# A change to a kernel

A Trainium2 kernel in raw Bass. Each change is traced through the code before it is run; then its result is given, and at the end why.

## The inputs

From the reference program:

~~~python
kernel_name = 'mk_adj_resnorm_d2_adj_r2_983db1'
~~~

The reference program's inputs, by name, type and shape:

~~~text
x: float32 [4096, 64]
adj: float32 [4096, 4096]
L0_gnn_relationship_features: float32 [4096, 64]
L0_gnn_W_obj: float32 [64, 64]
L0_gnn_b_obj: float32 [64]
L0_gnn_W_nobj: float32 [64, 64]
L0_gnn_b_nobj: float32 [64]
L0_gnn_W_rel: float32 [64, 64]
L0_gnn_b_rel: float32 [64]
L0_gnn_W_skip: float32 [64, 64]
L0_gnn_b_skip: float32 [64]
L0_gnn_Wa_w: float32 [128, 1]
L0_gnn_Wa_b: float32 [1]
L1_gnn_weight: float32 [64, 64]
L1_gnn_bias: float32 [64]
~~~

## The kernel

This version passes the check below.

~~~python
from contextlib import ExitStack
import concourse.bass as bass
from concourse import mybir
from concourse.alu_op_type import AluOpType as ALU
N, D, P = 4096, 64, 128
TILES = N // P
GT = 4
GROUPS = TILES // GT
QB = 8
UNITS = TILES // QB
QC = QB * P
ZC = 512
GW = GT * P
PAIRS = GROUPS // 2
PT = 2 * GT
RING = 4
LEAD = RING - 1
BT = 4
BATCHES = TILES // BT
MAX_NEIGH = 100
EPS = 1e-5
STEP = 128.0
OWN = 16384.0
SHIFT = 2.0 ** (127 - MAX_NEIGH)
ON = 2.0
WCOLS = 2 * D + 2
def build(nc, x, adj, rel, W_obj, b_obj, W_nobj, b_nobj, W_rel, b_rel, W_skip, b_skip, Wa_w, Wa_b,
          W_l1, b_l1, out):
    fp32, bf16, u16 = mybir.dt.float32, mybir.dt.bfloat16, mybir.dt.uint16
    ACT = mybir.ActivationFunctionType
    AX = mybir.AxisListType.X
    es = ExitStack()
    with es:
        def sb(name, shape, dt):
            return es.enter_context(nc.sbuf_tensor(name, shape, dt))
        def sem(name):
            return es.enter_context(nc.semaphore(name))
        packed = sb("packed", [P, GROUPS, TILES, P], u16)
        area_a = sb("area_a", [P, UNITS, GT, QC], fp32)
        stage = area_a[:, :, :, :].rearrange("p u t c -> p (u t c)").bitcast(u16).rearrange(
            "p (u a b t c) -> p u a b t c", u=UNITS, a=2, b=QB, t=GT)
        stage_bf = area_a[:, :, :, :].rearrange("p u t c -> p (u t c)").bitcast(bf16).rearrange(
            "p (u a b i) -> p u a b i", u=UNITS, a=2, b=QB)
        area_p = sb("area_p", [P, GT * QC], fp32)
        scores = area_p[:, :].rearrange("p (t c) -> p t c", t=GT)
        xr = area_p[:, :].rearrange("p (t c) -> p t c", t=TILES)
        x1 = area_p[:, 0:TILES * D].rearrange("p (t d) -> p t d", t=TILES)
        x1b = area_p[:, TILES * D:2 * TILES * D].rearrange("p (t d) -> p t d", t=TILES)
        area_y = sb("area_y", [P, TILES, D], fp32)
        base = sb("base", [P, TILES, D], fp32)
        parts = sb("parts", [P, TILES, 3 * D], bf16)
        y_parts = parts[:, 0:2 * GT, :].rearrange("p (h t) d -> p h t d", h=2)
        z_now = parts[:, 2 * GT:2 * GT + 6, :].rearrange("p t d -> p (t d)")[:, 0:2 * GW].rearrange("p (h i) -> p h i", h=2)
        area_z = sb("area_z", [P, 2, N], bf16)
        z_cols, z_rows = area_z[:, 0, :], area_z[:, 1, :]
        weights = area_z[:, 0, 0:2 * RING * GW].bitcast(u16).rearrange("p (a s i) -> p a s i", a=2, s=RING)
        weights_bf = area_z[:, 0, 0:2 * RING * GW].rearrange("p (a s i) -> p a s i", a=2, s=RING)
        x1t = area_z[0:D, 1, 0:2 * 2 * GW].bitcast(fp32).rearrange("p (h i) -> p h i", h=2)
        xrt = sb("xrt", [P, 2, GW], fp32)
        tmp_a = xrt[:, 0, :].rearrange("p (t d) -> p t d", t=QB)
        tmp_b = xrt[:, 1, :].rearrange("p (t d) -> p t d", t=QB)
        supp = sb("supp", [P, 2, BT, D], fp32)
        rest = sb("rest", [P, BT, D], fp32)
        rest_y = sb("rest_y", [P, GT, D], fp32)
        identf = sb("identf", [P, P], fp32)
        ident = sb("ident", [P, GT, P], bf16)
        upto = sb("upto", [P, P], bf16)
        beyond = sb("beyond", [P, P], bf16)
        w_all = sb("w_all", [P, WCOLS], fp32)
        w_agg = sb("w_agg", [P, D], fp32)
        w_l1 = sb("w_l1", [D, D], fp32)
        bias = sb("bias", [P, 6, D], fp32)
        wab = sb("wab", [P, 1], fp32)
        floor = sb("floor", [P, 1], fp32)
        cs = sb("cs", [P, 2, TILES], fp32)
        cs_rest = sb("cs_rest", [P, 2, TILES], fp32)
        cs_parts = sb("cs_parts", [P, TILES, 18], bf16)
        top = sb("top", [P, GT, 2], fp32)
        negmax = sb("negmax", [P, TILES, UNITS], fp32)
        sums = sb("sums", [P, TILES, UNITS], fp32)
        small = sb("small", [P, 8, TILES], fp32)
        share = sb("share", [P, TILES, UNITS], fp32)
        ln = sb("ln", [P, 8, QB], fp32)
        root_warm = sb("root_warm", [P, 1], fp32)
        acc = [es.enter_context(nc.psum_tensor(f"acc{i}", [P, 512], fp32)) for i in range(4)]
        zb = [es.enter_context(nc.psum_tensor(f"zb{i}", [P, 512], fp32)) for i in range(2)]
        tb = [es.enter_context(nc.psum_tensor(f"tb{i}", [P, 512], fp32)) for i in range(2)]
        w_loaded, zeroed, zeroed_z = sem("w_loaded"), sem("zeroed"), sem("zeroed_z")
        xr_loaded = [sem(f"xr_loaded{k}") for k in range(4)]
        ident_ready, consts = sem("ident_ready"), sem("consts")
        a_loaded = [sem(f"a_loaded{q}") for q in range(UNITS)]
        xrt_ready, xrt_saved, proj_ready, proj_saved = sem("xrt_ready"), sem("xrt_saved"), sem("proj_ready"), sem("proj_saved")
        cs_ready, zt_ready = sem("cs_ready"), sem("zt_ready")
        zc_saved, zr_saved = sem("zc_saved"), sem("zr_saved")
        y_saved, y_split = sem("y_saved"), sem("y_split")
        z_ready, z_free = sem("z_ready"), sem("z_free")
        t_ready, t_free = sem("t_ready"), sem("t_free")
        unit_read = sem("unit_read")
        max_ready, p_free = sem("max_ready"), sem("p_free")
        share_in, share_out = sem("share_in"), sem("share_out")
        var_ready, std_ready = sem("var_ready"), sem("std_ready")
        x1_ready, x1t_ready, x1t_saved = sem("x1_ready"), sem("x1t_ready"), sem("x1t_saved")
        s_ready, s_saved, s_split = sem("s_ready"), sem("s_saved"), sem("s_split")
        x1b_ready = sem("x1b_ready")
        staged = sem("staged")
        v_ready, w_ready, w_used = sem("v_ready"), sem("w_ready"), sem("w_used")
        acc_free = sem("acc_free")
        out_ready, out_done = sem("out_ready"), sem("out_done")
        dve_done, pool_done = sem("dve_done"), sem("pool_done")
        passed, passed_pool = sem("passed"), sem("passed_pool")
        adj_v = adj.rearrange("(g t p) c -> p g t c", t=GT, p=P)
        x_v = x.rearrange("(t p) d -> p t d", p=P)
        r_v = rel.rearrange("(t p) d -> p t d", p=P)
        out_v = out.rearrange("(t p) d -> p t d", p=P)
        def block_t(q, t, b):
            v = area_a[:, q, t, b * P:(b + 1) * P].bitcast(bf16)
            return v.rearrange("p (c h) -> p c h", h=2)[:, :, 1]
        block = es.enter_context(nc.Block())
        @block.sync
        def _(sp):
            for k in range(4):
                rows = slice(k * QB, (k + 1) * QB)
                if k == 1:
                    sp.wait_ge(w_loaded, 16 * 13)
                sp.dma_start(xr[:, rows, 0:D], x_v[:, rows, :]).then_inc(xr_loaded[k], 16)
                sp.dma_start(xr[:, rows, D:2 * D], r_v[:, rows, :]).then_inc(xr_loaded[k], 16)
            for q in range(UNITS):
                sp.dma_start(area_a[:, q, :, :], adj_v[:, 0, :, q * QC:(q + 1) * QC]).then_inc(a_loaded[q], 16)
            with sp.Fori(1, GROUPS) as g:
                for q in range(UNITS):
                    sp.wait_ge(unit_read, g * UNITS + (q + 1 - UNITS))
                    sp.wait_ge(z_free, (g * UNITS + (q + 1 - UNITS)) * QB + 2)
                    sp.dma_start(area_a[:, q, :, :], adj_v[:, bass.ds(g, 1), :, q * QC:(q + 1) * QC].rearrange("p g t c -> p (g t) c")).then_inc(a_loaded[q], 16)
            with sp.Fori(0, PAIRS) as g:
                sp.wait_ge(out_ready, g + 2)
                sp.dma_start(out_v[:, bass.ds(g * PT, PT), :], x1b[:, bass.ds(g * PT, PT), :]).then_inc(out_done, 16)
            sp.wait_ge(out_done, 16 * PAIRS)
        @block.gpsimd
        def _(pool):
            count = [0]
            def link(ins):
                count[0] += 1
                ins.then_inc(pool_done, 1)
                pool.wait_ge(pool_done, count[0])
            def diagonal(tile, fill):
                return nc.gpsimd.affine_select(out=tile, in_=tile, compare_op=ALU.not_equal, fill=fill, base=0,
                                               pattern=[[-1, P]], channel_multiplier=1)
            link(nc.gpsimd.memset(identf[:], 0.0))
            diagonal(identf[:, :], 1.0).then_inc(ident_ready, 1)
            for t in range(GT):
                nc.gpsimd.memset(ident[:, t, :], 0.0)
            nc.gpsimd.memset(floor[:], STEP * (MAX_NEIGH + 1) - OWN)
            nc.gpsimd.memset(upto[:], -STEP / ON)
            link(nc.gpsimd.memset(beyond[:], -STEP / ON))
            for t in range(GT):
                diagonal(ident[:, t, :], 2.0 ** t)
            nc.gpsimd.affine_select(out=upto[:, :], in_=upto[:, :], compare_op=ALU.is_ge, fill=0.0, base=0,
                                    pattern=[[-1, P]], channel_multiplier=1)
            link(nc.gpsimd.affine_select(out=beyond[:, :], in_=beyond[:, :], compare_op=ALU.is_ge, fill=0.0, base=0,
                                         pattern=[[1, P]], channel_multiplier=-1))
            diagonal(upto[:, :], (OWN - STEP) / ON)
            diagonal(beyond[:, :], -OWN / ON).then_inc(consts, 1)
            nc.gpsimd.memset(area_z[:, :, :].bitcast(fp32), 0.0).then_inc(zeroed_z, 1)
            pool.wait_ge(w_loaded, 16 * 13)
            nc.gpsimd.tensor_tensor(bias[:, 5, :], bias[:, 2, :], bias[:, 3, :], ALU.add)
            start = count[0]
            def split_y(g, half, first):
                y = area_y[:, bass.ds(g * GT, GT), :]
                hi, mid, lo = (y_parts[:, half, :, k * D:(k + 1) * D] for k in range(3))
                done = g * 3 + start
                def carry():
                    pool.sem_inc(passed_pool, 1)
                pool.wait_ge(y_saved, g + 1)
                carry()
                if not first:
                    pool.wait_ge(unit_read, (g - 1) * UNITS)
                    carry()
                nc.gpsimd.tensor_copy(hi, y).then_inc(pool_done, 1)
                pool.wait_ge(pool_done, done + 1)
                carry()
                nc.gpsimd.tensor_tensor(rest_y[:, :, :], y, hi, ALU.subtract).then_inc(pool_done, 1)
                pool.wait_ge(pool_done, done + 2)
                carry()
                nc.gpsimd.tensor_copy(mid, rest_y[:, :, :]).then_inc(pool_done, 1)
                pool.wait_ge(pool_done, done + 3)
                carry()
                nc.gpsimd.tensor_tensor(lo, rest_y[:, :, :], mid, ALU.subtract).then_inc(y_split, 1)
                pool.wait_ge(y_split, g * 2 + 1)
                carry()
                if first:
                    pool.wait_ge(zr_saved, 1)
                nc.gpsimd.tensor_copy(z_now[:, half, :], z_rows[:, bass.ds(g * GW, GW)]).then_inc(y_split, 1)
            for half in range(2):
                split_y(half, half, True)
            pool.wait_ge(zr_saved, 4)
            with pool.Fori(1, PAIRS) as gp:
                for half in range(2):
                    split_y(gp * 2 + half, half, False)
            for n in range(BATCHES):
                pool.wait_ge(x1_ready, n + 1)
                rows = slice(TILES - (n + 1) * BT, TILES - n * BT)
                nc.gpsimd.tensor_tensor(x1b[:, rows, :], x1[:, rows, :], bias[:, 4:5, :].broadcast_to([P, BT, D]), ALU.add).then_inc(x1b_ready, 1)
        @block.scalar
        def _(act):
            act.dma_start(bias[:, 0, :], b_nobj.partition_broadcast(P)).then_inc(w_loaded, 16)
            act.dma_start(bias[:, 1, :], b_skip.partition_broadcast(P)).then_inc(w_loaded, 16)
            act.dma_start(bias[:, 2, :], b_obj.partition_broadcast(P)).then_inc(w_loaded, 16)
            act.dma_start(bias[:, 3, :], b_rel.partition_broadcast(P)).then_inc(w_loaded, 16)
            act.dma_start(bias[:, 4, :], b_l1.partition_broadcast(P)).then_inc(w_loaded, 16)
            act.dma_start(wab[:, :], Wa_b.partition_broadcast(P)).then_inc(w_loaded, 16)
            act.dma_start(w_agg[0:D, :], W_obj).then_inc(w_loaded, 16)
            act.dma_start(w_agg[D:P, :], W_rel).then_inc(w_loaded, 16)
            act.dma_start(w_l1[:, :], W_l1).then_inc(w_loaded, 16)
            act.wait_ge(zeroed, 1)
            act.dma_start(w_all[0:D, 0:D], W_nobj).then_inc(w_loaded, 16)
            act.dma_start(w_all[0:D, D:2 * D], W_skip).then_inc(w_loaded, 16)
            act.dma_start(w_all[0:D, 2 * D:2 * D + 1], Wa_w[0:D, :]).then_inc(w_loaded, 16)
            act.dma_start(w_all[D:P, 2 * D + 1:2 * D + 2], Wa_w[D:2 * D, :]).then_inc(w_loaded, 16)
            for k in range(GROUPS):
                act.wait_ge(xrt_ready, k + 1)
                if k >= 2:
                    act.wait_ge(proj_ready, k - 1)
                nc.scalar.activation(xrt[:, k % 2, :], tb[k % 2][:, :], ACT.Copy).then_inc(xrt_saved, 1)
            act.wait_ge(zeroed_z, 1)
            for k in range(4):
                act.wait_ge(zt_ready, 2 * k + 1)
                nc.scalar.activation(z_cols[0:6, k * QC:(k + 1) * QC], [tb, zb][k % 2][0][:, :].bitcast(bf16)[0:6, :], ACT.Copy).then_inc(zc_saved, 1)
            act.wait_ge(zc_saved, 4)
            act.wait_ge(zr_saved, 4)
            act.sem_inc(t_free, 2)
            act.sem_inc(p_free, GT)
            with act.Fori(0, PAIRS) as gp:
                for g, q in [(gp * 2 + half, q) for half in range(2) for q in range(UNITS)]:
                    def exps(t):
                        act.wait_ge(max_ready, g * (UNITS * GT) + (q * GT + t + 1))
                        nc.scalar.activation(scores[:, t, :], scores[:, t, :], ACT.Exp,
                                             bias=negmax[:, bass.ds(g * GT + t, 1), q],
                                             accum_out=sums[:, bass.ds(g * GT + t, 1), q]).then_inc(p_free, 1)
                    def save_transpose(s):
                        act.wait_ge(t_ready, g * (2 * UNITS) + (2 * q + s + 1))
                        nc.scalar.activation(
                            packed[:, bass.ds(g, 1), q * QB + s * 4:q * QB + s * 4 + 4, :].rearrange("p g b i -> p (g b i)"),
                            tb[s][:, :], ACT.Copy).then_inc(t_free, 1)
                    exps(0)
                    save_transpose(0)
                    exps(1)
                    exps(2)
                    save_transpose(1)
                    exps(3)
            act.wait_ge(share_in, 1)
            nc.scalar.activation(share[:, :, :], share[:, :, :], ACT.Exp).then_inc(share_out, 1)
            nc.scalar.activation(root_warm[:, :], floor[:, :], ACT.Sqrt, scale=-1.0)
            def std(n):
                act.wait_ge(var_ready, n + 1)
                nc.scalar.activation(ln[:, 2, 0:BT], ln[:, 1, 0:BT], ACT.Sqrt).then_inc(std_ready, 1)
            def std_pair(p):
                act.wait_ge(var_ready, p + (BATCHES + 1))
                nc.scalar.activation(ln[:, 2, :], ln[:, 1, :], ACT.Sqrt).then_inc(std_ready, 1)
            def save_x1t(n):
                act.wait_ge(x1t_ready, n + 1)
                if n >= 2:
                    act.wait_ge(s_ready, n - 1)
                nc.scalar.activation(x1t[:, n % 2, :], tb[0][0:D, :], ACT.Copy).then_inc(x1t_saved, 1)
            def save_support(n):
                act.wait_ge(s_ready, n + 1)
                if n >= 2:
                    act.wait_ge(s_split, n - 1)
                nc.scalar.activation(supp[:, n % 2, :, :].rearrange("p t d -> p (t d)"), tb[1][:, 0:BT * D], ACT.Copy, scale=SHIFT).then_inc(s_saved, 1)
                act.wait_ge(s_saved, 2 * n + 1)
                nc.scalar.activation(parts[:, TILES - (n + 1) * BT:TILES - n * BT, 0:D], supp[:, n % 2, :, :], ACT.Copy).then_inc(s_saved, 1)
            def weigh(p, b, first):
                for a in range(2):
                    n = 2 * (TILES - 1 - b) + a
                    act.wait_ge(v_ready, p * (2 * TILES) + (n + 1))
                    if not (first and n < 2 * RING):
                        act.wait_ge(w_used, p * (2 * TILES) + (n + 1 - 2 * RING))
                    nc.scalar.activation(weights[:, a, b % RING, :], zb[a][:, :], ACT.Relu, bias=floor[:, 0:1]).then_inc(w_ready, 1)
            std(0)
            save_x1t(0)
            save_support(0)
            for b in reversed(range(TILES - LEAD, TILES)):
                weigh(0, b, True)
            std(1)
            for b in reversed(range(TILES - LEAD)):
                n = BATCHES - (b + LEAD) // BT
                at = (b + LEAD) % BT
                if n < BATCHES and at == 2:
                    save_x1t(n)
                if n < BATCHES and at == 1:
                    save_support(n)
                if n + 1 < BATCHES and at == 0:
                    std(n + 1)
                weigh(0, b, True)
            with act.Fori(1, PAIRS) as p:
                for b in reversed(range(TILES)):
                    weigh(p, b, False)
                    if b == TILES - 4 - LEAD:
                        std_pair(p - 1)
            std_pair(PAIRS - 1)
        @block.vector
        def _(dve):
            count = [0]
            def link(ins):
                count[0] += 1
                ins.then_inc(dve_done, 1)
                dve.wait_ge(dve_done, count[0])
            nc.vector.memset(w_all[:], 0.0).then_inc(zeroed, 1)
            nc.vector.memset(cs_parts[:, :, 3:9], 1.0)
            dve.wait_ge(w_loaded, 16 * 13)
            for k in range(GROUPS):
                if k % 2 == 0:
                    dve.wait_ge(xr_loaded[k // 2], 32)
                    rows = slice(k * GT, (k + 2) * GT)
                    link(nc.vector.tensor_tensor(base[:, rows, :], xr[:, rows, 0:D], bias[:, 1:2, :].broadcast_to([P, 2 * GT, D]), ALU.add))
                for h in range(2):
                    dve.wait_ge(proj_ready, 2 * k + h + 1)
                    rows = slice(k * GT + 2 * h, k * GT + 2 * h + 2)
                    z = zb[h][:, 0:2 * WCOLS].rearrange("p (t c) -> p t c", t=2)
                    nc.vector.tensor_copy(cs[:, 0, rows], z[:, :, 2 * D + 1])
                    nc.vector.tensor_scalar(cs[:, 1, rows], z[:, :, 2 * D], wab[:, 0:1], None, ALU.add)
                    y = nc.vector.tensor_tensor(area_y[:, rows, :], z[:, :, 0:D], bias[:, 0:1, :].broadcast_to([P, 2, D]), ALU.add)
                    if h:
                        y.then_inc(y_saved, 1)
                    nc.vector.tensor_tensor(base[:, rows, :], z[:, :, D:2 * D], base[:, rows, :], ALU.add).then_inc(proj_saved, 1)
            dve.wait_ge(proj_saved, 2 * GROUPS)
            hi, mid, lo = (cs_parts[:, :, :].rearrange("p t (k c) -> p k t c", k=2)[:, :, :, k] for k in range(3))
            link(nc.vector.tensor_copy(hi, cs[:, :, :]))
            link(nc.vector.tensor_tensor(cs_rest[:, :, :], cs[:, :, :], hi, ALU.subtract))
            link(nc.vector.tensor_copy(mid, cs_rest[:, :, :]))
            nc.vector.tensor_tensor(lo, cs_rest[:, :, :], mid, ALU.subtract).then_inc(cs_ready, 1)
            dve.wait_ge(zeroed_z, 1)
            for k in range(4):
                dve.wait_ge(zt_ready, 2 * k + 2)
                nc.vector.tensor_copy(z_rows[0:6, k * QC:(k + 1) * QC], [tb, zb][k % 2][1][:, :].bitcast(bf16)[0:6, :]).then_inc(zr_saved, 1)
            dve.wait_ge(zc_saved, 4)
            dve.wait_ge(zr_saved, 4)
            dve.sem_inc(z_free, 2)
            def unit(g, q):
                dve.wait_ge(a_loaded[q], g * 16 + 16)
                first = g * (UNITS * QB) + q * QB
                def neg_max(t):
                    dve.wait_ge(z_free, first + (2 * t + 4))
                    nc.vector.tensor_scalar(negmax[:, bass.ds(g * GT + t, 1), q], top[:, t, 0:1], top[:, t, 1:2], -1.0,
                                            ALU.max, ALU.mult).then_inc(max_ready, 1)
                for t in range(GT):
                    dve.wait_ge(p_free, g * (UNITS * GT) + (q * GT + t + 1))
                    for h in range(2):
                        dve.wait_ge(z_ready, first + (2 * t + h + 1))
                        cols = slice(h * ZC, (h + 1) * ZC)
                        dve.sem_inc(passed, 1)
                        nc.vector.tensor_tensor_reduce(out=scores[:, t, cols], in0=area_a[:, q, t, cols], in1=zb[h][:, :],
                                                       scale=1.0, scalar=-3.0e38, op0=ALU.mult, op1=ALU.max,
                                                       accum_out=top[:, t, h:h + 1]).then_inc(z_free, 1)
                    if t:
                        neg_max(t - 1)
                neg_max(GT - 1)
            with dve.Fori(0, PAIRS) as gp:
                for half in range(2):
                    for q in range(UNITS):
                        unit(gp * 2 + half, q)
            def unpack(p, c, first, groups=(0, 1)):
                if not first:
                    dve.wait_ge(v_ready, p * (2 * TILES) + (2 * (1 - c * QB) if c else 0))
                for a in groups:
                    src = packed[:, bass.ds(p * 2 + a, 1), c * QB:(c + 1) * QB, :].rearrange("p g b i -> p (g b) i")
                    for t in range(GT):
                        last = nc.vector.tensor_scalar(stage[:, UNITS - 1 - c, a, :, t, :], src, 1 << t, 14 - t,
                                                       ALU.bitwise_and, ALU.logical_shift_left)
                if 1 in groups:
                    last.then_inc(staged, 1)
            dve.wait_ge(unit_read, GROUPS * UNITS - UNITS + 1)
            dve.wait_ge(z_free, GROUPS * UNITS * QB + 2)
            dve.wait_ge(t_free, (GROUPS - 1) * UNITS * 2 + 2)
            unpack(0, 3, True, (0,))
            dve.wait_ge(p_free, GROUPS * UNITS * GT + GT)
            dve.wait_ge(max_ready, GROUPS * UNITS * GT)
            low, total, inverse, rho = (small[:, k, :] for k in range(4))
            link(nc.vector.tensor_reduce(low, negmax[:, :, :], AX, ALU.min))
            nc.vector.tensor_tensor(share[:, :, :], low.unsqueeze(2).broadcast_to([P, TILES, UNITS]), negmax[:, :, :],
                                    ALU.subtract).then_inc(share_in, 1)
            dve.wait_ge(unit_read, GROUPS * UNITS)
            dve.wait_ge(y_split, 2 * GROUPS)
            def save_aggregate(m):
                nc.vector.tensor_tensor(area_y[:, m * QB:(m + 1) * QB, :], acc[m][:, :].rearrange("p (t d) -> p t d", t=QB),
                                        bias[:, 5:6, :].broadcast_to([P, QB, D]), ALU.add).then_inc(acc_free, 1)
            save_aggregate(3)
            dve.wait_ge(share_out, 1)
            link(nc.vector.tensor_tensor(share[:, :, :], share[:, :, :], sums[:, :, :], ALU.mult))
            link(nc.vector.tensor_reduce(total, share[:, :, :], AX, ALU.add))
            link(nc.vector.reciprocal(inverse, total))
            link(nc.vector.tensor_tensor(share[:, :, :], share[:, :, :], inverse.unsqueeze(2).broadcast_to([P, TILES, UNITS]), ALU.mult))
            link(nc.vector.tensor_reduce(rho, share[:, :, :], AX, ALU.add))
            def norm_a(step, y, w):
                total, var, square = ln[:, 0, 0:w], ln[:, 1, 0:w], tmp_b[:, 0:w, :]
                step(nc.vector.tensor_reduce(total, y, AX, ALU.add))
                step(nc.vector.scalar_tensor_tensor(y, total.unsqueeze(2).broadcast_to([P, w, D]), -1.0 / D, y, ALU.mult, ALU.add))
                step(nc.vector.tensor_tensor(square, y, y, ALU.mult))
                step(nc.vector.tensor_reduce(var, square, AX, ALU.add))
                nc.vector.tensor_scalar(var, var, 1.0 / D, EPS, ALU.mult, ALU.add).then_inc(var_ready, 1)
            def norm_b(step, y, dst, w):
                var, root, inv, half = (ln[:, k, 0:w] for k in range(1, 5))
                step(nc.vector.reciprocal(inv, root))
                step(nc.vector.tensor_tensor(half, var, inv, ALU.mult))
                step(nc.vector.scalar_tensor_tensor(half, half, -0.5, inv, ALU.mult, ALU.mult))
                step(nc.vector.scalar_tensor_tensor(inv, half, 1.5, inv, ALU.add, ALU.mult))
                return nc.vector.tensor_tensor(dst, y, inv.unsqueeze(2).broadcast_to([P, w, D]), ALU.mult)
            def batch_rows(n):
                return slice(TILES - (n + 1) * BT, TILES - n * BT)
            def batch_a(n):
                y = tmp_a[:, 0:BT, :]
                dve.wait_ge(acc_free, 1 + n // 2)
                if n:
                    dve.wait_ge(x1_ready, n)
                for j in range(BT):
                    t = TILES - (n + 1) * BT + j
                    last = nc.vector.scalar_tensor_tensor(tmp_a[:, j, :], area_y[:, t, :], rho[:, t:t + 1], base[:, t, :], ALU.mult, ALU.add)
                link(last)
                norm_a(link, y, BT)
            def batch_b(n):
                dve.wait_ge(std_ready, n + 1)
                norm_b(link, tmp_a[:, 0:BT, :], x1[:, batch_rows(n), :], BT).then_inc(x1_ready, 1)
            def split_support(n):
                hi, mid, lo = (parts[:, batch_rows(n), k * D:(k + 1) * D] for k in range(3))
                dve.wait_ge(s_saved, 2 * n + 2)
                link(nc.vector.tensor_tensor(rest[:, :, :], supp[:, n % 2, :, :], hi, ALU.subtract))
                link(nc.vector.tensor_copy(mid, rest[:, :, :]))
                link(nc.vector.tensor_tensor(lo, rest[:, :, :], mid, ALU.subtract))
                dve.sem_inc(s_split, 1)
            batch_a(0)
            batch_b(0)
            unpack(0, 3, True, (1,))
            save_aggregate(2)
            save_aggregate(1)
            save_aggregate(0)
            split_support(0)
            batch_a(1)
            batch_b(1)
            unpack(0, 2, True)
            for n in range(2, BATCHES):
                batch_a(n)
                split_support(n - 1)
                batch_b(n)
                if n == 3:
                    unpack(0, 1, True)
                if n == 4:
                    unpack(0, 0, True)
            split_support(BATCHES - 1)
            def take(p, step):
                dve.wait_ge(out_ready, p + 1)
                for a in range(2):
                    dve.wait_ge(w_used, p * (2 * TILES) + (2 * TILES - 1 + a))
                    for h in range(2):
                        nc.vector.tensor_reduce(tmp_a[:, 4 * a + 2 * h:4 * a + 2 * h + 2, :],
                                                acc[2 * a + h][:, 0:6 * D].rearrange("p (t k d) -> p t d k", t=2, k=3),
                                                AX, ALU.add).then_inc(acc_free, 1)
            def finish_a(p, step):
                rows = bass.ds(p * PT, PT) if not isinstance(p, int) else slice(p * PT, (p + 1) * PT)
                dve.wait_ge(acc_free, p * 4 + 8)
                step(nc.vector.tensor_tensor(tmp_a, tmp_a, x1b[:, rows, :], ALU.add))
                norm_a(step, tmp_a, PT)
            def finish_b(p, step):
                rows = bass.ds(p * PT, PT) if not isinstance(p, int) else slice(p * PT, (p + 1) * PT)
                dve.wait_ge(std_ready, p + (BATCHES + 1))
                norm_b(step, tmp_a, x1b[:, rows, :], PT).then_inc(out_ready, 1)
            dve.wait_ge(x1b_ready, BATCHES)
            dve.wait_ge(x1_ready, BATCHES)
            dve.sem_inc(out_ready, 1)
            before, STEPS = count[0], 9
            with dve.Fori(1, PAIRS) as p:
                here = [0]
                def step(ins):
                    here[0] += 1
                    ins.then_inc(dve_done, 1)
                    dve.wait_ge(dve_done, p * STEPS + (before - STEPS + here[0]))
                for c in (3, 2, 1):
                    unpack(p, c, False)
                take(p - 1, step)
                finish_a(p - 1, step)
                unpack(p, 0, False)
                finish_b(p - 1, step)
                assert here[0] == STEPS
            count[0] += STEPS * (PAIRS - 1)
            take(PAIRS - 1, link)
            finish_a(PAIRS - 1, link)
            finish_b(PAIRS - 1, link)
        @block.tensor
        def _(pe):
            mm = nc.tensor.matmul
            pe.wait_ge(ident_ready, 1)
            def transpose_xr(k):
                if k >= 2:
                    pe.wait_ge(xrt_saved, k - 1)
                if k % 2 == 0:
                    pe.wait_ge(xr_loaded[k // 2], 32)
                for j in range(GT):
                    last = nc.tensor.transpose(tb[k % 2][:, j * P:(j + 1) * P], xr[:, k * GT + j, :], identf[:, :])
                last.then_inc(xrt_ready, 1)
            transpose_xr(0)
            pe.wait_ge(w_loaded, 16 * 13)
            for k in range(GROUPS):
                if k + 1 < GROUPS:
                    transpose_xr(k + 1)
                pe.wait_ge(xrt_saved, k + 1)
                for j in range(GT):
                    if k and j % 2 == 0:
                        pe.wait_ge(proj_saved, 2 * k - 1 + j // 2)
                    t = k * GT + j
                    lhs = xrt[:, k % 2, j * P:(j + 1) * P]
                    mm(zb[j // 2][:, (j % 2) * WCOLS:(j % 2 + 1) * WCOLS], lhs, w_all[:, :], start=j % 2 == 0, stop=True, skip_group_check=True)
                    last = mm(acc[t // QB][:, (t % QB) * D:(t % QB + 1) * D], lhs, w_agg[:, :], start=t % QB == 0, stop=True, skip_group_check=True)
                    if j % 2:
                        last.then_inc(proj_ready, 1)
            pe.wait_ge(consts, 1)
            pe.wait_ge(cs_ready, 1)
            pe.wait_ge(proj_saved, 2 * GROUPS)
            for k in range(4):
                for i in range(2):
                    if k >= 2:
                        pe.wait_ge([zc_saved, zr_saved][i], k - 1)
                    for j in range(QB):
                        last = nc.tensor.transpose([tb, zb][k % 2][i][:, :].bitcast(bf16)[0:6, j * P:(j + 1) * P],
                                                   cs_parts[:, k * QB + j, 6 * i:6 * i + 6], ident[:, 0, :])
                    last.then_inc(zt_ready, 1)
            pe.wait_ge(zc_saved, 4)
            pe.wait_ge(zr_saved, 4)
            def unit(g, half, q):
                pe.wait_ge(a_loaded[q], g * 16 + 16)
                for b in range(QB):
                    t, h = b // 2, b % 2
                    pe.wait_ge(z_free, g * (UNITS * QB) + (q * QB + b + 1))
                    mm(zb[h][:, :], z_now[:, half, t * P:(t + 1) * P], z_cols[:, q * QC + h * ZC:q * QC + (h + 1) * ZC],
                       start=True, stop=True).then_inc(z_ready, 1)
                    s = b // 4
                    if b % 4 == 0:
                        pe.wait_ge(t_free, g * (2 * UNITS) + (2 * q + s + 1))
                    for t in range(GT):
                        lhs = block_t(q, t, b)
                        last = mm(tb[s][:, (b % 4) * P:(b % 4 + 1) * P], lhs, ident[:, t, :],
                                  start=b % 4 == 0 and t == 0, stop=True, skip_group_check=True)
                        if b % 4 == 3 and t == GT - 1:
                            last.then_inc(t_ready, 1)
                        for k in range(3):
                            last = mm(acc[q][:, b * D:(b + 1) * D], lhs, y_parts[:, half, t, k * D:(k + 1) * D],
                                      start=False, stop=True, skip_group_check=True)
                last.then_inc(unit_read, 1)
            with pe.Fori(0, PAIRS) as gp:
                for half in range(2):
                    g = gp * 2 + half
                    pe.wait_ge(y_split, g * 2 + 2)
                    for q in range(UNITS):
                        unit(g, half, q)
            def transpose_x1(n):
                pe.wait_ge(x1_ready, n + 1)
                if n:
                    pe.wait_ge(x1t_saved, n)
                for j in range(BT):
                    last = nc.tensor.transpose(tb[0][0:D, j * P:(j + 1) * P], x1[:, TILES - (n + 1) * BT + j, :], identf[:, :])
                last.then_inc(x1t_ready, 1)
            def support(n):
                pe.wait_ge(x1t_saved, n + 1)
                if n:
                    pe.wait_ge(s_saved, 2 * n - 1)
                for j in range(BT):
                    last = mm(tb[1][:, j * D:(j + 1) * D], x1t[:, n % 2, j * P:(j + 1) * P], w_l1[:, :], start=j == 0, stop=True, skip_group_check=True)
                last.then_inc(s_ready, 1)
            def unpacked(b, a):
                return stage_bf[:, UNITS - 1 - b // QB, a, b % QB, :]
            def count_up_to(b, a):
                mm(zb[a][:, :], upto[:, :], unpacked(b, a), start=b == TILES - 1, stop=True, skip_group_check=True).then_inc(v_ready, 1)
            def count_beyond(b, a):
                mm(zb[a][:, :], beyond[:, :], unpacked(b, a), start=False, stop=True, skip_group_check=True)
            def count(p, b):
                if b % QB == QB - 1:
                    pe.wait_ge(staged, p * 4 + (4 - b // QB))
                for a in range(2):
                    n = 2 * (TILES - 1 - b) + a
                    if not (isinstance(p, int) and p == 0 and n < 2):
                        pe.wait_ge(w_ready, p * (2 * TILES) + (n - 1))
                    if b < TILES - 1:
                        count_beyond(b + 1, a)
                    count_up_to(b, a)
            def products(p, b):
                for a in range(2):
                    n = 2 * (TILES - 1 - b) + a
                    pe.wait_ge(w_ready, p * (2 * TILES) + (n + 1))
                    for t in range(GT):
                        if b == TILES - 1 and t % 2 == 0:
                            pe.wait_ge(acc_free, p * 4 + (2 * a + t // 2 + 1))
                        last = mm(acc[2 * a + t // 2][:, (t % 2) * 3 * D:(t % 2 + 1) * 3 * D],
                                  weights_bf[:, a, b % RING, t * P:(t + 1) * P], parts[:, b, :],
                                  start=b == TILES - 1 and t % 2 == 0, stop=True, skip_group_check=True)
                    last.then_inc(w_used, 1)
            def pair(p, first, last):
                for b in reversed(range(TILES)):
                    if first and b % BT == BT - 1:
                        pe.wait_ge(s_split, BATCHES - b // BT)
                    if first and b == TILES - 1:
                        pe.wait_ge(acc_free, 4)
                    if b >= LEAD:
                        count(p, b - LEAD)
                    elif not last:
                        count(p + 1, b - LEAD + TILES)
                    products(p, b)
                    if first and b >= BT:
                        n = BATCHES - b // BT
                        if b % BT == 3:
                            transpose_x1(n)
                        if b % BT == 2:
                            support(n)
            pe.wait_ge(unit_read, GROUPS * UNITS)
            pe.wait_ge(z_free, GROUPS * UNITS * QB + 2)
            pe.wait_ge(t_free, GROUPS * UNITS * 2 + 2)
            transpose_x1(0)
            support(0)
            for b in reversed(range(TILES - LEAD, TILES)):
                count(0, b)
            pair(0, True, False)
            with pe.Fori(1, PAIRS - 1) as p:
                pair(p, False, False)
            pair(PAIRS - 1, False, True)
_ORDER = ["x", "adj", "L0_gnn_relationship_features", "L0_gnn_W_obj", "L0_gnn_b_obj", "L0_gnn_W_nobj", "L0_gnn_b_nobj",
          "L0_gnn_W_rel", "L0_gnn_b_rel", "L0_gnn_W_skip", "L0_gnn_b_skip", "L0_gnn_Wa_w", "L0_gnn_Wa_b",
          "L1_gnn_weight", "L1_gnn_bias"]
def kernel(**inputs):
    import numpy as np
    import concourse.bacc as bacc
    from concourse.bass_utils import run_bass_kernel_spmd
    nc = bacc.Bacc("TRN2", target_bir_lowering=False, num_devices=1)
    arrays, args = {}, []
    for name in _ORDER:
        a = np.ascontiguousarray(inputs[name])
        arrays[f"in_{name}"] = a
        args.append(nc.dram_tensor(f"in_{name}", a.shape, mybir.dt.from_np(a.dtype), kind="ExternalInput").ap())
    out = nc.dram_tensor("out", (N, D), mybir.dt.float32, kind="ExternalOutput").ap()
    build(nc, *args, out)
    r = run_bass_kernel_spmd(nc, [arrays], core_ids=[0])
    return r.results[0]["out"]
~~~

## The check

Each version is built for the chip and then run in the instruction-level simulator with its race detector on. The run must end, and the outputs must be finite and agree with the reference within bounds. A version can fail by a data race, a semaphore race, a deadlock, NaN or inf, wrong values, a read of memory that it has not written, or a refusal by the build. The simulator fills memory that was never written with NaN and refuses most reads of bytes that still belong to an earlier tile.

## Change 1, to the kernel above

~~~diff
--- before.py
+++ after.py
@@ -13,7 +13,7 @@
 GW = GT * P
 PAIRS = GROUPS // 2
 PT = 2 * GT
-RING = 4
+RING = 8
 LEAD = RING - 1
 BT = 4
 BATCHES = TILES // BT
@@ -45,17 +45,17 @@
         scores = area_p[:, :].rearrange("p (t c) -> p t c", t=GT)
         xr = area_p[:, :].rearrange("p (t c) -> p t c", t=TILES)
         x1 = area_p[:, 0:TILES * D].rearrange("p (t d) -> p t d", t=TILES)
-        x1b = area_p[:, TILES * D:2 * TILES * D].rearrange("p (t d) -> p t d", t=TILES)
+        x1t = area_p[0:D, TILES * D:TILES * D + 2 * GW].rearrange("p (h i) -> p h i", h=2)
         area_y = sb("area_y", [P, TILES, D], fp32)
         base = sb("base", [P, TILES, D], fp32)
+        x1b = base
         parts = sb("parts", [P, TILES, 3 * D], bf16)
         y_parts = parts[:, 0:2 * GT, :].rearrange("p (h t) d -> p h t d", h=2)
         z_now = parts[:, 2 * GT:2 * GT + 6, :].rearrange("p t d -> p (t d)")[:, 0:2 * GW].rearrange("p (h i) -> p h i", h=2)
         area_z = sb("area_z", [P, 2, N], bf16)
         z_cols, z_rows = area_z[:, 0, :], area_z[:, 1, :]
-        weights = area_z[:, 0, 0:2 * RING * GW].bitcast(u16).rearrange("p (a s i) -> p a s i", a=2, s=RING)
-        weights_bf = area_z[:, 0, 0:2 * RING * GW].rearrange("p (a s i) -> p a s i", a=2, s=RING)
-        x1t = area_z[0:D, 1, 0:2 * 2 * GW].bitcast(fp32).rearrange("p (h i) -> p h i", h=2)
+        weights_bf = area_z[:, :, :].rearrange("p a (s i) -> p a s i", s=RING)
+        weights = weights_bf.bitcast(u16)
         xrt = sb("xrt", [P, 2, GW], fp32)
         tmp_a = xrt[:, 0, :].rearrange("p (t d) -> p t d", t=QB)
         tmp_b = xrt[:, 1, :].rearrange("p (t d) -> p t d", t=QB)
@@ -85,6 +85,7 @@
         acc = [es.enter_context(nc.psum_tensor(f"acc{i}", [P, 512], fp32)) for i in range(4)]
         zb = [es.enter_context(nc.psum_tensor(f"zb{i}", [P, 512], fp32)) for i in range(2)]
         tb = [es.enter_context(nc.psum_tensor(f"tb{i}", [P, 512], fp32)) for i in range(2)]
+        b_loaded, acc_copied = sem("b_loaded"), sem("acc_copied")
         w_loaded, zeroed, zeroed_z = sem("w_loaded"), sem("zeroed"), sem("zeroed_z")
         xr_loaded = [sem(f"xr_loaded{k}") for k in range(4)]
         ident_ready, consts = sem("ident_ready"), sem("consts")
@@ -115,13 +116,16 @@
         def block_t(q, t, b):
             v = area_a[:, q, t, b * P:(b + 1) * P].bitcast(bf16)
             return v.rearrange("p (c h) -> p c h", h=2)[:, :, 1]
+        def support_after(n):
+            rows_end = TILES - n * BT
+            return {1: rows_end + 1, BATCHES - 1: LEAD}.get(n, rows_end + 2)
         block = es.enter_context(nc.Block())
         @block.sync
         def _(sp):
             for k in range(4):
                 rows = slice(k * QB, (k + 1) * QB)
                 if k == 1:
-                    sp.wait_ge(w_loaded, 16 * 13)
+                    sp.wait_ge(w_loaded, 16 * 6)
                 sp.dma_start(xr[:, rows, 0:D], x_v[:, rows, :]).then_inc(xr_loaded[k], 16)
                 sp.dma_start(xr[:, rows, D:2 * D], r_v[:, rows, :]).then_inc(xr_loaded[k], 16)
             for q in range(UNITS):
@@ -147,6 +151,10 @@
                                                pattern=[[-1, P]], channel_multiplier=1)
             link(nc.gpsimd.memset(identf[:], 0.0))
             diagonal(identf[:, :], 1.0).then_inc(ident_ready, 1)
+            for k, b in enumerate((b_nobj, b_skip, b_obj, b_rel, b_l1)):
+                pool.dma_start(bias[:, k, :], b.partition_broadcast(P)).then_inc(b_loaded, 16)
+            pool.dma_start(wab[:, :], Wa_b.partition_broadcast(P)).then_inc(b_loaded, 16)
+            pool.dma_start(w_l1[:, :], W_l1).then_inc(b_loaded, 16)
             for t in range(GT):
                 nc.gpsimd.memset(ident[:, t, :], 0.0)
             nc.gpsimd.memset(floor[:], STEP * (MAX_NEIGH + 1) - OWN)
@@ -161,7 +169,7 @@
             diagonal(upto[:, :], (OWN - STEP) / ON)
             diagonal(beyond[:, :], -OWN / ON).then_inc(consts, 1)
             nc.gpsimd.memset(area_z[:, :, :].bitcast(fp32), 0.0).then_inc(zeroed_z, 1)
-            pool.wait_ge(w_loaded, 16 * 13)
+            pool.wait_ge(b_loaded, 16 * 7)
             nc.gpsimd.tensor_tensor(bias[:, 5, :], bias[:, 2, :], bias[:, 3, :], ALU.add)
             start = count[0]
             def split_y(g, half, first):
@@ -202,15 +210,8 @@
                 nc.gpsimd.tensor_tensor(x1b[:, rows, :], x1[:, rows, :], bias[:, 4:5, :].broadcast_to([P, BT, D]), ALU.add).then_inc(x1b_ready, 1)
         @block.scalar
         def _(act):
-            act.dma_start(bias[:, 0, :], b_nobj.partition_broadcast(P)).then_inc(w_loaded, 16)
-            act.dma_start(bias[:, 1, :], b_skip.partition_broadcast(P)).then_inc(w_loaded, 16)
-            act.dma_start(bias[:, 2, :], b_obj.partition_broadcast(P)).then_inc(w_loaded, 16)
-            act.dma_start(bias[:, 3, :], b_rel.partition_broadcast(P)).then_inc(w_loaded, 16)
-            act.dma_start(bias[:, 4, :], b_l1.partition_broadcast(P)).then_inc(w_loaded, 16)
-            act.dma_start(wab[:, :], Wa_b.partition_broadcast(P)).then_inc(w_loaded, 16)
             act.dma_start(w_agg[0:D, :], W_obj).then_inc(w_loaded, 16)
             act.dma_start(w_agg[D:P, :], W_rel).then_inc(w_loaded, 16)
-            act.dma_start(w_l1[:, :], W_l1).then_inc(w_loaded, 16)
             act.wait_ge(zeroed, 1)
             act.dma_start(w_all[0:D, 0:D], W_nobj).then_inc(w_loaded, 16)
             act.dma_start(w_all[0:D, D:2 * D], W_skip).then_inc(w_loaded, 16)
@@ -247,6 +248,10 @@
                     exps(2)
                     save_transpose(1)
                     exps(3)
+            act.wait_ge(unit_read, GROUPS * UNITS)
+            act.wait_ge(y_split, 2 * GROUPS)
+            for m in (2, 1, 0):
+                nc.scalar.activation(area_y[:, m * QB:(m + 1) * QB, :].rearrange("p t d -> p (t d)"), acc[m][:, :], ACT.Copy).then_inc(acc_copied, 1)
             act.wait_ge(share_in, 1)
             nc.scalar.activation(share[:, :, :], share[:, :, :], ACT.Exp).then_inc(share_out, 1)
             nc.scalar.activation(root_warm[:, :], floor[:, :], ACT.Sqrt, scale=-1.0)
@@ -275,22 +280,24 @@
                     if not (first and n < 2 * RING):
                         act.wait_ge(w_used, p * (2 * TILES) + (n + 1 - 2 * RING))
                     nc.scalar.activation(weights[:, a, b % RING, :], zb[a][:, :], ACT.Relu, bias=floor[:, 0:1]).then_inc(w_ready, 1)
-            std(0)
-            save_x1t(0)
+            for b in reversed(range(TILES - LEAD, TILES)):
+                if b == TILES - 6:
+                    std(0)
+                if b == TILES - LEAD:
+                    save_x1t(0)
+                weigh(0, b, True)
             save_support(0)
-            for b in reversed(range(TILES - LEAD, TILES)):
-                weigh(0, b, True)
             std(1)
-            for b in reversed(range(TILES - LEAD)):
-                n = BATCHES - (b + LEAD) // BT
-                at = (b + LEAD) % BT
-                if n < BATCHES and at == 2:
-                    save_x1t(n)
-                if n < BATCHES and at == 1:
-                    save_support(n)
-                if n + 1 < BATCHES and at == 0:
-                    std(n + 1)
-                weigh(0, b, True)
+            for b in reversed(range(-1, TILES - LEAD)):
+                for n in range(1, BATCHES):
+                    if b + LEAD == support_after(n):
+                        save_x1t(n)
+                    if b + LEAD == support_after(n) - 1:
+                        save_support(n)
+                    if n > 1 and b + LEAD == TILES - (n - 1) * BT:
+                        std(n)
+                if b >= 0:
+                    weigh(0, b, True)
             with act.Fori(1, PAIRS) as p:
                 for b in reversed(range(TILES)):
                     weigh(p, b, False)
@@ -306,7 +313,7 @@
                 dve.wait_ge(dve_done, count[0])
             nc.vector.memset(w_all[:], 0.0).then_inc(zeroed, 1)
             nc.vector.memset(cs_parts[:, :, 3:9], 1.0)
-            dve.wait_ge(w_loaded, 16 * 13)
+            dve.wait_ge(b_loaded, 16 * 7)
             for k in range(GROUPS):
                 if k % 2 == 0:
                     dve.wait_ge(xr_loaded[k // 2], 32)
@@ -358,20 +365,19 @@
                 for half in range(2):
                     for q in range(UNITS):
                         unit(gp * 2 + half, q)
-            def unpack(p, c, first, groups=(0, 1)):
+            def unpack(p, c, first):
                 if not first:
                     dve.wait_ge(v_ready, p * (2 * TILES) + (2 * (1 - c * QB) if c else 0))
-                for a in groups:
+                for a in range(2):
                     src = packed[:, bass.ds(p * 2 + a, 1), c * QB:(c + 1) * QB, :].rearrange("p g b i -> p (g b) i")
                     for t in range(GT):
                         last = nc.vector.tensor_scalar(stage[:, UNITS - 1 - c, a, :, t, :], src, 1 << t, 14 - t,
                                                        ALU.bitwise_and, ALU.logical_shift_left)
-                if 1 in groups:
-                    last.then_inc(staged, 1)
+                last.then_inc(staged, 1)
             dve.wait_ge(unit_read, GROUPS * UNITS - UNITS + 1)
             dve.wait_ge(z_free, GROUPS * UNITS * QB + 2)
             dve.wait_ge(t_free, (GROUPS - 1) * UNITS * 2 + 2)
-            unpack(0, 3, True, (0,))
+            unpack(0, 3, True)
             dve.wait_ge(p_free, GROUPS * UNITS * GT + GT)
             dve.wait_ge(max_ready, GROUPS * UNITS * GT)
             low, total, inverse, rho = (small[:, k, :] for k in range(4))
@@ -380,10 +386,8 @@
                                     ALU.subtract).then_inc(share_in, 1)
             dve.wait_ge(unit_read, GROUPS * UNITS)
             dve.wait_ge(y_split, 2 * GROUPS)
-            def save_aggregate(m):
-                nc.vector.tensor_tensor(area_y[:, m * QB:(m + 1) * QB, :], acc[m][:, :].rearrange("p (t d) -> p t d", t=QB),
-                                        bias[:, 5:6, :].broadcast_to([P, QB, D]), ALU.add).then_inc(acc_free, 1)
-            save_aggregate(3)
+            nc.vector.tensor_tensor(area_y[:, 3 * QB:4 * QB, :], acc[3][:, :].rearrange("p (t d) -> p t d", t=QB),
+                                    bias[:, 5:6, :].broadcast_to([P, QB, D]), ALU.add).then_inc(acc_free, 1)
             dve.wait_ge(share_out, 1)
             link(nc.vector.tensor_tensor(share[:, :, :], share[:, :, :], sums[:, :, :], ALU.mult))
             link(nc.vector.tensor_reduce(total, share[:, :, :], AX, ALU.add))
@@ -408,7 +412,12 @@
                 return slice(TILES - (n + 1) * BT, TILES - n * BT)
             def batch_a(n):
                 y = tmp_a[:, 0:BT, :]
-                dve.wait_ge(acc_free, 1 + n // 2)
+                if n % 2 == 0 and n:
+                    dve.wait_ge(acc_copied, n // 2)
+                    rows = slice(TILES - (n + 2) * BT, TILES - n * BT)
+                    link(nc.vector.tensor_tensor(area_y[:, rows, :], area_y[:, rows, :], bias[:, 5:6, :].broadcast_to([P, 2 * BT, D]), ALU.add))
+                if n == 0:
+                    dve.wait_ge(acc_free, 1)
                 if n:
                     dve.wait_ge(x1_ready, n)
                 for j in range(BT):
@@ -428,19 +437,17 @@
                 dve.sem_inc(s_split, 1)
             batch_a(0)
             batch_b(0)
-            unpack(0, 3, True, (1,))
-            save_aggregate(2)
-            save_aggregate(1)
-            save_aggregate(0)
+            unpack(0, 2, True)
+            dve.wait_ge(acc_copied, 3)
+            dve.sem_inc(acc_free, 3)
             split_support(0)
             batch_a(1)
             batch_b(1)
-            unpack(0, 2, True)
             for n in range(2, BATCHES):
                 batch_a(n)
                 split_support(n - 1)
                 batch_b(n)
-                if n == 3:
+                if n == 2:
                     unpack(0, 1, True)
                 if n == 4:
                     unpack(0, 0, True)
@@ -496,7 +503,7 @@
                     last = nc.tensor.transpose(tb[k % 2][:, j * P:(j + 1) * P], xr[:, k * GT + j, :], identf[:, :])
                 last.then_inc(xrt_ready, 1)
             transpose_xr(0)
-            pe.wait_ge(w_loaded, 16 * 13)
+            pe.wait_ge(w_loaded, 16 * 6)
             for k in range(GROUPS):
                 if k + 1 < GROUPS:
                     transpose_xr(k + 1)
@@ -601,19 +608,20 @@
                     elif not last:
                         count(p + 1, b - LEAD + TILES)
                     products(p, b)
-                    if first and b >= BT:
-                        n = BATCHES - b // BT
-                        if b % BT == 3:
-                            transpose_x1(n)
-                        if b % BT == 2:
-                            support(n)
+                    if first:
+                        for n in range(1, BATCHES):
+                            if b == support_after(n) + 1:
+                                transpose_x1(n)
+                            if b == support_after(n):
+                                support(n)
             pe.wait_ge(unit_read, GROUPS * UNITS)
             pe.wait_ge(z_free, GROUPS * UNITS * QB + 2)
-            pe.wait_ge(t_free, GROUPS * UNITS * 2 + 2)
-            transpose_x1(0)
-            support(0)
             for b in reversed(range(TILES - LEAD, TILES)):
                 count(0, b)
+                if b == TILES - 6:
+                    pe.wait_ge(t_free, GROUPS * UNITS * 2 + 2)
+                    transpose_x1(0)
+            support(0)
             pair(0, True, False)
             with pe.Fori(1, PAIRS - 1) as p:
                 pair(p, False, False)
~~~

### Trace

**Step 1. Hunks in order.**
- RING 4→8, so LEAD is 7.
- `x1t` moves to `area_p[0:D, 2048:3072]`. `x1b` becomes `base`. `weights` covers all of `area_z`.
- New semaphores `b_loaded` and `acc_copied`; new helper `support_after`.
- The sync, PE, DVE and Pool load waits change. Seven loads move to Pool.
- ACT copies `acc[2,1,0]` to `area_y`. Its weigh, std and save schedule is rewritten.
- `unpack` loses `groups`. DVE saves only acc3, adds `bias[:,5]` in `batch_a`, and uses `sem_inc(acc_free, 3)`.
- The PE prologue and the placement of `transpose_x1`/`support` change.

**Step 2. Shapes and space.** `area_z` has 4096 columns per half, so `s=8` gives i=512=GW. The u16 view keeps the element size. `x1t` has 1024 floats over h=2, giving 512 each, and ends at 3072 of 4096. `base` is `[P,32,64]`, the old `x1b` shape. No SBUF tensor is added, so space is unchanged.

**Step 3. Loads.** `w_loaded` now has w_agg×2 and w_all×4, which is 6. `b_loaded` has five biases, wab and w_l1, which is 7. Both constants match. Does PE read `w_l1` without a wait? `support` follows `x1t_saved`, then `x1t_ready`, then `x1_ready` from DVE, which waited `b_loaded, 16 * 7`. The path is transitive and complete. DVE no longer waits for `w_all`, but it touches it only with the memset that precedes `zeroed`. A plain partition-broadcast load from Pool is legal on SWDGE.

**Step 4. Weights over z_rows.** Pool reads `z_rows` in the `z_now` copy, which increments `y_split`, ending at 16. PE reads `z_cols` up to `unit_read` 32. ACT now has `act.wait_ge(unit_read, GROUPS * UNITS)` and `act.wait_ge(y_split, 2 * GROUPS)` before any weigh. Both old readers are finished before the first Relu writes.

**Step 5. `x1t` over scores, `x1b` over base.** The `x1t` columns are scores t=2. ACT saves after `x1t_ready`, which descends from DVE's full `p_free` wait, so DVE and ACT are done with scores. `x1` occupies 0..2047 and is disjoint. Pool writes base rows of batch n after `x1_ready` n+1. DVE read those same rows in `batch_a(n)`, linked earlier. Later batches read other rows. The base writes from projection precede everything.

**Step 6. Aggregates.** ACT writes area_y rows 16-23, 8-15 and 0-7. Pool's reads of area_y end with `y_split` 16, so that is safe. DVE reads acc3 meanwhile, in another bank, and PE is writing zb banks. `batch_a(2)` waits `acc_copied` 1 for rows 16..24. `batch_a(4)` waits 2 for 8..16, and `batch_a(6)` waits 3 for 0..8. The bias add is linked before the scalar_tensor_tensor. `batch_a(1)` uses rows 24-27, from acc3, seen through `acc_free` 1 in `batch_a(0)`. Each row gets the bias once.

**Step 7. `acc_free`.** DVE has seen the first increment before `sem_inc(acc_free, 3)`, and has seen `acc_copied` 3. PE's `wait_ge(acc_free, 4)` therefore covers all four banks. `finish_a` wants p*4+8, which is 4 plus four per take, and that still matches.

**Step 8. `unpack(0,3)` whole, earlier.** It writes stage unit 0 after `unit_read` 29, with DVE's own reads complete. Its sources are packed groups 0 and 1, and `t_free` 58 shows groups up to 6 saved. `unpack(0,2)`, (0,1) and (0,0) run after `unit_read` 32. Staged counts 1..4 keep the order c=3,2,1,0.

**Step 9. Prologue deadlock?** PE counts b=31..26. Count 26 needs `w_ready` 9 and 10, given by weigh 31..27. PE then waits `t_free` 66 and `x1_ready` 1. ACT, after weigh 27, runs `std(0)`. DVE's `batch_a(0)` gives `var_ready`, its needs `share_in`/`share_out` having come before the weighs. `batch_b(0)` follows and PE transposes. ACT does weigh 26 and `save_x1t(0)`. PE's count 25 needs `w_ready` 12, which is present. Then weigh 25, `support(0)` and `save_support(0)` proceed. DVE's `split_support(0)` gives `s_split` 1, and `batch_a(1)` gives `var_ready` 2 for `std(1)`. No cycle appears.

**Step 10. Pair 0, first trips.** `support_after` is 29, 26, 22, 18, 14, 10, 7 for n=1..7. At b=31 PE needs `s_split` 1 and counts 24 (`w_ready` 13, 14). At b=30 it counts 23 (staged 2), then transposes n=1, with `x1_ready` 2 available. ACT at B=b+LEAD=29 saves x1t(1). PE's b=29 count 22 needs at most `w_ready` 18, given by weigh 23. `support(1)` follows. At B=28 ACT saves support(1) and then `std(2)`; DVE's `batch_a(2)` comes before `split_support(1)`, so `var_ready` 3 is reachable. At b=27 PE needs `s_split` 2, from that split. `transpose_x1(2)` needs `x1_ready` 3, after `std(2)`.

**Step 11. Middle and last trips.** n=4: PE transposes at b=19 and supports at b=18; ACT acts at B=18, 17, with `std(4)` earlier at B=20 and the split needed at b=15. n=7: `std(7)` is at B=8, before weigh 1. PE at b=8 counts 1 from weigh 2, does its products, then waits `x1_ready` 8, which `batch_b(7)` supplies. At B=7 ACT runs `save_x1t(7)` and weigh 0. PE b=7 supports; at B=6 (b=-1) ACT runs `save_support(7)`. PE b=6 waits staged 5: DVE passes `split_support(7)` and then `unpack(1,3)`, needing `v_ready` 18, long met. `s_split` 8 is needed only at b=3.

**Step 12. Ring and buffer reuse.** weigh n waits `w_used` n-15. Slot b%8 was last used by n-16, so its product is complete. For p=1, b=31 that is 49, meaning b=7, a=0; PE did products(7) before counting (1,31) at b=6. `tb[0]` reuse waits `x1t_saved` n; `tb[1]` reuse waits `s_saved` 2n-1. x1t halves wait `s_ready` n-1 and supp halves wait `s_split` n-1, which is 1 for n=2 and long met.

**Step 13. Dynamic pairs.** Take(p-1) precedes `unpack(p,0)` and needs only products of p-1, whose lookahead counts stop at (p,25) and need staged p*4+1. `std_pair` at b=21 follows DVE's `finish_a`, which does not need later weighs. `unpack(p,0)` wants `v_ready` 64p, already reached. Three more `link` calls raise `count[0]`, and `before` is read afterwards, so the waits follow.

**Step 14. Forecast.** No fault survives. The riskiest new access is the Relu write over `z_rows`, closed by `act.wait_ge(y_split, 2 * GROUPS)`. Next is the new interleaving at n=7, closed by the b=-1 trip. A pass is forecast, the leftover doubt lying in the long schedule.

Verdict before the run: it passes the check (chance of passing: 88 in 100).

### Result

The version passed the check.

## Why change 1 passed

A near version deadlocked:

~~~text
DeadlockException: Deadlock detected!
simulate(): machine quiescent with 8 timeline(s) still parked — deadlock:
  The program has branches, so an instruction said to be still to come may never run.
  Core 0: DVE is stuck at I-2748 (TensorTensor, kernel.py:431): s_saved (Sem140) is 14 and must be >= 16. Everything found on this core that adds to it has run; ACT I-1204 (Activation, kernel.py:272) is the last in program order.
  Core 0: PE is stuck at I-5085 (EventSemaphore, just before kernel.py:573): staged (Sem143) is 4 and must be >= 5. DVE I-2795 (TensorScalarPtr, kernel.py:371) would add 1, but comes 17 instructions after I-2748, where DVE is stuck; 3 more instructions would add to it.
[cut]
~~~

From that version to this one:

~~~diff
--- before.py
+++ after.py
@@ -117,4 +117,7 @@
             v = area_a[:, q, t, b * P:(b + 1) * P].bitcast(bf16)
             return v.rearrange("p (c h) -> p c h", h=2)[:, :, 1]
+        def support_after(n):
+            rows_end = TILES - n * BT
+            return {1: rows_end + 1, BATCHES - 1: LEAD}.get(n, rows_end + 2)
         block = es.enter_context(nc.Block())
         @block.sync
@@ -286,14 +289,14 @@
             save_support(0)
             std(1)
-            for b in reversed(range(TILES - LEAD)):
-                n = BATCHES - (b + LEAD) // BT
-                at = (b + LEAD) % BT
-                if n < BATCHES and at == (1 if n == 1 else 2):
-                    save_x1t(n)
-                if n < BATCHES and at == (0 if n == 1 else 1):
-                    save_support(n)
-                if n + 1 < BATCHES and at == 0:
-                    std(n + 1)
-                weigh(0, b, True)
+            for b in reversed(range(-1, TILES - LEAD)):
+                for n in range(1, BATCHES):
+                    if b + LEAD == support_after(n):
+                        save_x1t(n)
+                    if b + LEAD == support_after(n) - 1:
+                        save_support(n)
+                    if n > 1 and b + LEAD == TILES - (n - 1) * BT:
+                        std(n)
+                if b >= 0:
+                    weigh(0, b, True)
             with act.Fori(1, PAIRS) as p:
                 for b in reversed(range(TILES)):
@@ -606,10 +609,10 @@
                         count(p + 1, b - LEAD + TILES)
                     products(p, b)
-                    if first and b >= BT:
-                        n = BATCHES - b // BT
-                        if b % BT == (2 if n == 1 else 3):
-                            transpose_x1(n)
-                        if b % BT == (1 if n == 1 else 2):
-                            support(n)
+                    if first:
+                        for n in range(1, BATCHES):
+                            if b == support_after(n) + 1:
+                                transpose_x1(n)
+                            if b == support_after(n):
+                                support(n)
             pe.wait_ge(unit_read, GROUPS * UNITS)
             pe.wait_ge(z_free, GROUPS * UNITS * QB + 2)
~~~

The easiest break was batch 7, the last support batch, now that `LEAD` is 7. In pair 0 the scalar engine's index `b + LEAD` goes from 31 down to 7 while `b` stays at 0 or more.

The near version placed `save_x1t(7)` at index 6 and `save_support(7)` at index 5, so its loop never issued either. Each `save_support` adds 2 to `s_saved`. Seven of them give the message's 14, while `split_support(7)` needs 16. DVE stops there, so the unpack for pair 1 never brings `staged` to 5, and PE parks on that wait. PE was also to issue `support(7)` at b = 6, behind that same `staged` wait in `count(1, 31)`.

Two lines prevent this. `{1: rows_end + 1, BATCHES - 1: LEAD}` puts PE's `transpose_x1(7)` at b = 8 and `support(7)` at b = 7, before the wait at b = 6. `reversed(range(-1, TILES - LEAD))` adds a trip with index 6 where `save_support(7)` runs, and `if b >= 0` keeps `weigh` out of it. `s_saved` then reaches 16, DVE goes on to `unpack(1, 3)`, and `staged` reaches 5.

The rule comes from the code and the message: a wait needs its increments issued, and not behind an instruction that depends on that wait.

The trace in hindsight. Step 11 decided it: it placed batch 7 at b = 8 and 7 on PE and at indices 7 and 6 on the scalar engine, ahead of the `staged` 5 wait, which is the place where the near version stopped. Steps 9, 10 and 12 closed the prologue, the early batches and the ring reuse. The pass settles for this simulated run the doubt over the long schedule. The reuse of `base` and `area_z` and the Pool-issued loads on a chip were not run.

To carry over. When a lookahead such as `LEAD` grows, list the last trips of each engine's loop and check that every side batch is still issued, and before any wait that depends on it.
